# A change to a kernel

A Trainium2 kernel in raw Bass. Each change is traced through the code before it is run; then its result is given, and at the end why.

## The inputs

From the reference program:

~~~python
kernel_name = 'mk_prb_d1_jaxref_r4_ea2a1b'
~~~

The reference program's inputs, by name, type and shape:

~~~text
L0_attn_u: float32 [1, 2048, 1024]
L0_attn_Lambda_ri: float32 [64, 2]
L0_attn_p_ri: float32 [64, 2]
L0_attn_q_ri: float32 [64, 2]
L0_attn_Vc_ri: float32 [64, 64, 2]
L0_attn_Ct_ri: float32 [1, 64, 2]
L0_attn_Bp: float32 [64, 1]
L0_attn_D: float32 [1]
L0_attn_log_step: float32 [1]
L0_ffn_gate_Wq: int32 [2752, 512]
L0_ffn_up_Wq: int32 [2752, 512]
L0_ffn_down_Wq: int32 [1024, 1376]
L0_ffn_gate_scale: float32 [2752, 16]
L0_ffn_gate_zero: float32 [2752, 16]
L0_ffn_up_scale: float32 [2752, 16]
L0_ffn_up_zero: float32 [2752, 16]
L0_ffn_down_scale: float32 [1024, 43]
L0_ffn_down_zero: float32 [1024, 43]
~~~

## The kernel

This version passes the check below. Parts that the changes do not touch are left out, as marked.

~~~python
import numpy as np
import concourse.bass as bass
from concourse import mybir
from contextlib import ExitStack
S, H, I, NS = 2048, 1024, 2752, 64
P = 128
GROUP = 64
CH = 2 * P
NG = I // CH
TAIL = (I - NG * CH) // 2
SB = 512
NB = S // SB
KC = H // P
NT = S // P
# ... lines 15 to 21 stand in the diff
                        lam_d, p_d, q_d, vc_d, ct_d, bp_d, d_d, ls_d,
                        ident_d, flip_d, angle_d, small_d, dft_d, twiddle_d, out_d):
    f32, f16, i32 = mybir.dt.float32, mybir.dt.float16, mybir.dt.int32
    ALU, ACT, AX = mybir.AluOpType, mybir.ActivationFunctionType, mybir.AxisListType
    ctx = ExitStack()
    with ctx:
        def sb(name, shape, dt=f32):
            return ctx.enter_context(nc.sbuf_tensor(name, shape, dt))
        def sem(name):
            return ctx.enter_context(nc.semaphore(name))
        acc = sb("acc", [P, NT, H])
        xh = sb("xh", [P, KC, S], f16)
        xl = sb("xl", [P, KC, S], f16)
        w_gu = [sb(f"w_gu{i}", [P, 2, 2, KC, CH], f16) for i in range(2)]
        w_dn = sb("w_dn", [P, 2, 2, H], f16)
        hh = sb("hh", [P, 2, 2, SB], f16)
        hl = sb("hl", [P, 2, 2, SB], f16)
        sil = sb("sil", [P, 2, SB])
        hf = sb("hf", [P, 2, SB])
        raw = sb("raw", [P, 2, SLAB], i32)
        sz = sb("sz", [P, 2, 2 * SLAB])
        wf = sb("wf", [P, 2, 2 * SLAB])
        ident = sb("ident", [P, P])
        stats = sb("stats", [P, 2, 2, 6])
        mv = sb("mv", [P, NT, 2])
        negm = sb("negm", [P, NT])
        vs = sb("vs", [P, NT])
        rstd = sb("rstd", [P, NT])
        nmr = sb("nmr", [P, NT])
        half = sb("half", [P, 1])
        par = sb("par", [P, 5, 2])
        vcb = sb("vcb", [P, NS, 2])
        bpb = sb("bpb", [P, NS])
        vw = sb("vw", [P, 8])
        sc = sb("sc", [P, 8])
        d_sb = sb("d_sb", [1, 1])
        cs8 = sb("cs8", [P, 2, M8])
# ... lines 59 to 64 stand in the diff
            .rearrange("p (j h) -> p j h", j=4)
        strip = w_gu[1][:, 0, :, :, :].rearrange("p b k c -> p b (k c)")\
            .rearrange("p b (n t) -> p b n t", n=2)
        angle = sz
        kshift = wf
# ... lines 70 to 72 left out
        krow = raw[0:M8, 1, P:2 * P].bitcast(f32)
        pg = [ctx.enter_context(nc.psum_tensor(f"pg{i}", [P, SB], f32)) for i in range(2)]
        pu = [ctx.enter_context(nc.psum_tensor(f"pu{i}", [P, SB], f32)) for i in range(2)]
        po = [ctx.enter_context(nc.psum_tensor(f"po{i}", [P, SB], f32)) for i in range(4)]
        kpad = nc.dram_tensor("kpad", [CH + L], f32, kind="Internal").ap()
        x_in = [sem(f"x_in{j}") for j in range(4 + NB - 1)]
        slab_in = [sem(f"slab_in{j}") for j in range(2)]
        ident_in, par_in, tab_in, kpad_out, kshift_in, out_done = \
            (sem(n) for n in ("ident_in", "par_in", "tab_in", "kpad_out", "kshift_in", "out_done"))
        consts, stat_done, rstd_done, xn_done, xt_done, xhi_done, xlo_done = \
            (sem(n) for n in ("consts", "stat_done", "rstd_done", "xn_done", "xt_done", "xhi_done", "xlo_done"))
        gate_done, up_done, down_done, silu_done, hf_done, hhi_done, hlo_done, acc_done = \
            (sem(n) for n in ("gate_done", "up_done", "down_done", "silu_done", "hf_done", "hhi_done",
                              "hlo_done", "acc_done"))
        wprep_done, whi_done, wlo_done, dve_order = \
            (sem(n) for n in ("wprep_done", "whi_done", "wlo_done", "dve_order"))
        dve_order_loop = sem("dve_order_loop")
        step_done, cauchy_done, s4_read, dft_done, krow_done, kzero_done, kt_done = \
            (sem(n) for n in ("step_done", "cauchy_done", "s4_read", "dft_done", "krow_done",
# ... lines 92 to 102 stand in the diff
        def sz_view(slot, k, tail):
            n = rows(tail) if k >= 4 else P
            w = words(k, tail)
            if k >= 4:
                v = sz[0:n, slot, 0:2 * w].rearrange("p (z w) -> p z w", z=2)
# ... lines 108 to 110 left out
        def wf_view(slot, k, tail, dt=f32):
            n = rows(tail) if k >= 4 else P
            w = words(k, tail)
# ... lines 114 to 118 left out
        def w_flat(slot, k, tail):
            n = rows(tail) if k >= 4 else P
            w = words(k, tail)
            if k >= 4:
                return wf[0:n, slot, 0:2 * w].rearrange("p (a w) -> p a w", a=2)
            return wf[0:n, slot, 0:2 * w].rearrange("p (c w) -> p c w", c=4)
# ... lines 125 to 132 stand in the diff
        def _(sp):
            def load_slab(g, k, tail=False, free=True):
                slot = k % 2
                if free:
                    sp.wait_ge(wprep_done, 6 * g + k - 1)
                n = rows(tail) if k >= 4 else P
                w = words(k, tail)
# ... lines 140 to 145 left out
                else:
                    r = (raw_gate, raw_up, raw_down)[k // 2]
                    z = (sz_gate, sz_up, sz_down)[k // 2]
                    r = r[bass.ds(g, 1), :, (k % 2) * w:(k % 2 + 1) * w].rearrange("g p w -> (g p) w")
                    z = z[bass.ds(g, 1), :, (k % 2) * 2 * w:(k % 2 + 1) * 2 * w].rearrange("g q w -> (g q) w")
# ... lines 151 to 153 left out
            def load_x(b):
                sp.dma_start(acc[:, 4 * b:4 * b + 4, :],
                             x_d[b * SB:(b + 1) * SB, :].rearrange("(j p) h -> p j h", p=P)).then_inc(x_in[3 + b], 16)
# ... lines 157 to 165 left out
            for h2 in range(2):
                for i, src in enumerate((lam_d, p_d, q_d, ct_d)):
                    sp.dma_start(par[h2 * NS:(h2 + 1) * NS, i, :], src).then_inc(par_in, 16)
# ... lines 169 to 180 left out
            sp.wait_ge(wprep_done, 6 * NG + 6)
# ... lines 182 to 188 left out
            sp.dma_start(kpad[0:CH][None, :], zrow[0:1, :]).then_inc(kpad_out, 16)
            sp.wait_ge(krow_done, 1)
            sp.dma_start(kpad[CH:CH + L].rearrange("(b a) -> b a", b=M8), krow).then_inc(kpad_out, 16)
# ... lines 192 to 198 left out
            sp.wait_ge(out_done, 16 * NT)
        @block.gpsimd
        def _(pool):
            pool.memset(half[:, :], -0.5).then_inc(pool_order, 1)
            pool.memset(zrow[:, :], 0.0).then_inc(kzero_done, 1)
            pool.memset(sc[:, 7:8], float(np.e)).then_inc(pool_order, 1)
            pool.wait_ge(pool_order, 2)
            def x_rstd(j):
                pool.wait_ge(stat_done, j + 1)
                pool.tensor_tensor(rstd[:, j:j + 1], vs[:, j:j + 1], half[:, :], ALU.pow).then_inc(pool_order, 1)
                pool.wait_ge(pool_order, j + 3)
                pool.tensor_tensor(nmr[:, j:j + 1], negm[:, j:j + 1], rstd[:, j:j + 1], ALU.mult)\
                    .then_inc(rstd_done, 1)
            def w_low(g, k, parity, tail=False):
                pool.wait_ge(whi_done, 6 * g + k + 1)
                pool.tensor_tensor(w_dest(parity, k, 1, tail), w_flat(k % 2, k, tail), w_dest(parity, k, 0, tail),
                                   ALU.subtract).then_inc(wlo_done, 1)
            def h_low(g, b, t, tail=False):
                n = rows(tail)
# ... lines 218 to 232 stand in the diff
                        if b == 3:
                            w_low(g + 1, 3, 1 - parity, next_tail)
                    h_low(g, b, 1, tail)
                    if not tail and b == 2:
                        w_low(g + 1, 1, 1 - parity, next_tail)
                        w_low(g + 1, 2, 1 - parity, next_tail)
# ... lines 239 to 249 stand in the diff
                for half_turn in range(2):
                    group(2 * it + (LOOP[0] + half_turn), (LOOP[0] + half_turn) % 2)
            group(NG - 1, (NG - 1) % 2, next_tail=True)
            group(NG, NG % 2, tail=True)
        @block.scalar
        def _(act):
# ... lines 256 to 259 left out
            def normalize(j):
                act.wait_ge(rstd_done, j + 1)
                act.wait_ge(x_in[min(j, 3 + j // 4)], 16)
                if j >= 4:
                    act.wait_ge(xt_done, 2 * j - 6)
                act.activation(xn[:, j % 4, :], acc[:, j, :], ACT.Identity, scale=rstd[:, j:j + 1],
                               bias=nmr[:, j:j + 1]).then_inc(xn_done, 1)
            def x_high(j):
                for hf2 in range(2):
                    act.wait_ge(xt_done, 2 * j + hf2 + 1)
# ... lines 270 to 350 stand in the diff
            def x_transpose(j):
                pe.wait_ge(xn_done, j + 1)
                for hf2 in range(2):
                    if j >= 2:
                        pe.wait_ge(xlo_done, 2 * j + hf2 - 3)
                    for kk in range(4):
                        first_h = 2 * P * (2 * hf2 + kk % 2) + kk // 2
# ... lines 358 to 365 stand in the diff
                    pe.wait_ge((silu_done, hf_done)[mat], idx - 1)
                w = w_gu[parity]
                toks = slice(b * SB, (b + 1) * SB)
                for k in range(KC):
# ... lines 370 to 376 stand in the diff
                n = rows(tail)
                pe.wait_ge(hlo_done, 8 * g + 2 * b + 2)
                for d in range(8):
                    st, hd = d // 2, d % 2
                    if not (first and b == 0 and d < 4):
                        pe.wait_ge(acc_done, 32 * g + 8 * b + d - 3)
                    for t in range(2):
                        for hp, wp in ((hh, 0), (hh, 1), (hl, 0)):
                            last = pe.matmul(po[d % 4][:, :], hp[0:n, b % 2, t, st * P:(st + 1) * P],
                                             w_dn[0:n, wp, t, hd * SB:(hd + 1) * SB],
# ... lines 387 to 442 stand in the diff
            for n in range(2):
                for c in range(2):
                    pe.matmul((pg, pu)[n][c][:, :], flip, kshift[:, n, c * SB:(c + 1) * SB],
                              start=True, stop=True).then_inc(flip_done, 1)
            down(NG, NB - 1, True)
            pe.wait_ge(slo_done, 4)
            for st in range(NT):
                for c in range(2):
                    d = 2 * st + c
                    pe.wait_ge(acc_done, 32 * (NG + 1) - 3 + min(d, 3))
                    if d >= 4:
                        pe.wait_ge(conv_added, d - 3)
                    chunks = [k for k in range(KC) if 2 * P * (2 * (k // 4) + k % 2) < (c + 1) * SB]
                    for k in chunks:
                        h0, nib = 2 * P * (2 * (k // 4) + k % 2), (k // 2) % 2
                        t0 = max(c * SB, h0)
                        for xp, sp_ in ((xh, 0), (xh, 1), (xl, 0)):
                            last = pe.matmul(po[d % 4][:, t0 - c * SB:SB], xp[:, k, st * P:(st + 1) * P],
                                             strip[:, sp_, nib, t0 - h0:(c + 1) * SB - h0],
                                             start=(k == 0 and xp is xh and sp_ == 0),
                                             stop=(k == chunks[-1] and xp is xl))
                    last.then_inc(conv_done, 1)
        @block.vector
        def _(dve):
            chain = [0]
            def link(ins):
                chain[0] += 1
                ins.then_inc(dve_order, 1)
                dve.wait_ge(dve_order, chain[0])
            def x_stats(j):
                dve.wait_ge(x_in[min(j, 3 + j // 4)], 16)
                for c in range(2):
                    last = dve.bn_stats(stats[:, j % 2, c, :], acc[:, j, c * SB:(c + 1) * SB])
                link(last)
                link(dve.bn_aggr(mv[:, j, :], stats[:, j % 2, :, :].rearrange("p c s -> p (c s)")))
                link(dve.tensor_scalar(negm[:, j:j + 1], mv[:, j, 0:1], -1.0, None, ALU.mult))
                dve.tensor_scalar(vs[:, j:j + 1], mv[:, j, 1:2], XS ** -2, EPS * XS ** -2, ALU.mult, ALU.add)\
                    .then_inc(stat_done, 1)
            def x_low(j):
                for hf2 in range(2):
                    dst = (slice(None), slice(4 * hf2, 4 * hf2 + 4), slice(j * P, (j + 1) * P))
# ... lines 484 to 496 stand in the diff
                if free:
                    dve.wait_ge(wlo_done, n - 1)
                q = wf_view(slot, k, tail, i32)
                w = wf_view(slot, k, tail)
                r = raw_view(slot, k, tail)
                if k < 4:
                    r = r.rearrange("p (c w) -> p c w", c=2)
                scale, zero = sz_view(slot, k, tail)
                dve.tensor_scalar(q[:, 0], r, 4, 15, ALU.arith_shift_right, ALU.bitwise_and)
                dve.tensor_scalar(q[:, 1], r, 15, None, ALU.bitwise_and).then_inc(dve_order_loop, 1)
                dve.wait_ge(dve_order_loop, 2 * n + 1)
                dve.tensor_tensor(w, q, zero, ALU.subtract).then_inc(dve_order_loop, 1)
                dve.wait_ge(dve_order_loop, 2 * n + 2)
                for nib in range(2):
# ... lines 511 to 525 stand in the diff
                    dve.wait_ge(down_done, 32 * g + 8 * b + d + 1)
                    dve.scalar_tensor_tensor(out=part, in0=po[d % 4][:, :], scalar=1.0 / WS, in1=part,
                                             op0=ALU.mult, op1=ALU.add).then_inc(acc_done, 1)
            def resolvent():
# ... lines 530 to 533 left out
                link(dve.tensor_tensor(t3, vcb[:, :, :].rearrange("p n r -> p r n"),
                                       bpb[:, None, :].broadcast_to((P, 2, NS)), ALU.mult))
                link(dve.tensor_reduce(par[:, 4, :], t3, AX.X, ALU.add))
# ... lines 537 to 540 left out
                for dst, src in ((ar, (3, 2)), (br, (4, 1))):
                    for j in range(2):
                        dve.tensor_copy(dst[:, j:j + 1], par[:, src[j], 0:1])
                for dst, src in ((ai, (3, 2)), (bi, (4, 1))):
                    for j in range(2):
                        last = dve.tensor_copy(dst[:, j:j + 1], par[:, src[j], 1:2])
# ... lines 547 to 551 left out
                for o, (a, b_) in zip(m, ((ar, br), (ai, bi), (ar, bi), (ai, br))):
                    i0, i1 = outer(a, b_)
                    last = dve.tensor_tensor(o, i0, i1, ALU.mult)
# ... lines 555 to 568 left out
                dve.wait_ge(up_done, 8 * NG)
# ... lines 570 to 581 left out
                dve.tensor_tensor(res, res, re, ALU.mult).then_inc(resolvent_done, 1)
            def cauchy_sums():
                dve.wait_ge(cauchy_done, 1)
                sums = pg[0][:, 0:8 * M8].rearrange("p (m j) -> p j m", j=8)
                dve.tensor_copy(e[:, 3:11, :], sums).then_inc(s4_read, 1)
            def roots():
                dve.wait_ge(s4_read, 1)
# ... lines 589 to 591 left out
                mul, add, sub = ALU.mult, ALU.add, ALU.subtract
# ... lines 593 to 613 left out
                link(dve.tensor_tensor(t[10], t[10], t[6], mul))
                dve.tensor_tensor(t[8], r00, t[8], sub)
                link(dve.tensor_tensor(t[10], i00, t[10], sub))
# ... lines 617 to 619 left out
                link(dve.tensor_tensor(t[3], si, t[8], mul))
                dve.tensor_tensor(e[:, 1, :], t[0], t[1], sub)
                link(dve.tensor_tensor(e[:, 2, :], t[2], t[3], add))
                dve.tensor_scalar(e[:, 0, :], e[:, 2, :], -1.0, None, mul).then_inc(roots_done, 1)
            def kernel_columns():
                dve.wait_ge(dft_done, 1)
                y = e[:, 3:5, :].rearrange("p r m -> p (r m)")
                dve.tensor_copy(y, pg[0][:, 0:2 * M8]).then_inc(s4_read, 1)
                dve.wait_ge(s4_read, 2)
                prod = e[:, 5:21, :].rearrange("p a m -> p (a m)").rearrange("p (b i) -> p b i", b=M8)
                link(dve.tensor_tensor(prod, twiddle.rearrange("p (b i) -> p b i", b=M8),
# ... lines 631 to 698 stand in the diff
    ang = np.pi * l / L
    angle = np.stack([np.cos(ang), np.sin(ang)])
    small = np.stack([np.cos(ang).reshape(P, M8), np.sin(ang).reshape(P, M8)], axis=1)
    a = np.arange(P)
    th = 2 * np.pi * np.outer(a, a) / P
    dft = np.stack([np.cos(th), np.sin(th)], axis=1)
    t = a[:, None, None] + P * np.arange(M8)[None, :, None]
    tw = 2 * np.pi * t * np.arange(M8)[None, None, :] / L
    twiddle = np.concatenate([np.cos(tw), -np.sin(tw)], axis=2) / L
    f = np.float32
    return {"ident": np.eye(P, dtype=f), "flip": np.eye(P, dtype=f)[::-1].copy(), "angle": angle.astype(f),
            "small": small.astype(f), "dft": dft.astype(f), "twiddle": twiddle.reshape(P, -1).astype(f)}
# ... lines 711 to 723 stand in the diff
def _down_sz(scale, zero):
    t = np.stack([scale.T, zero.T]).reshape(2, I // GROUP, 2, H // 2)
    t = t.transpose(1, 2, 0, 3).reshape(I // GROUP, 2 * H)
    return t[:4 * NG].reshape(NG, 4, 2 * H), t[4 * NG:]
def kernel(**inputs):
    import concourse.bacc as _bacc
    from concourse.bass_utils import run_bass_kernel_spmd as _run
    a = {k.replace("L0_attn_", "").replace("L0_ffn_", ""): np.asarray(v) for k, v in inputs.items()}
    rg, tg = _proj_words(a["gate_Wq"])
    ru, tu = _proj_words(a["up_Wq"])
    rd, td = _down_words(a["down_Wq"])
# ... lines 735 to 740 stand in the diff
              "tsz_gate": tzg, "tsz_up": tzu, "tsz_down": tzd,
              "lam": a["Lambda_ri"], "p": a["p_ri"], "q": a["q_ri"], "vc": a["Vc_ri"],
              "ct": a["Ct_ri"].reshape(NS, 2), "bp": a["Bp"], "d": a["D"], "ls": a["log_step"]}
    arrays.update(_constants())
    nc = _bacc.Bacc("TRN2", target_bir_lowering=False, num_devices=1)
    feeds, args = {}, []
    for name, arr in arrays.items():
        arr = np.ascontiguousarray(arr)
        feeds[f"in_{name}"] = arr
        args.append(nc.dram_tensor(f"in_{name}", arr.shape, mybir.dt.from_np(arr.dtype), kind="ExternalInput").ap())
# ... lines 751 to 753 left out
    return r.results[0]["out"].reshape(1, S, H)
~~~

## The check

Each version is built for the chip and then run in the instruction-level simulator with its race detector on. The run must end, and the outputs must be finite and agree with the reference within bounds. A version can fail by a data race, a semaphore race, a deadlock, NaN or inf, wrong values, a read of memory that it has not written, or a refusal by the build. The simulator fills memory that was never written with NaN and refuses most reads of bytes that still belong to an earlier tile. The race detector takes semaphore waits and drains, with what follows from them, as order. Queue order serves between TensorE's matmuls and transposes, except in the row-tile case below; on another engine it does not order a compute instruction's write after an earlier compute instruction's read, whatever the distance. It also counts as data races, when nothing orders them, two engines on one PSUM bank and 32-partition quadrant, reads included; two matmuls from different row tiles of one tiling mode into one bank and quadrant; and two Pool instructions in which different Q7 cores both read or both write the same 16 partitions, the cores being counted from each operand's start partition. A wait on an engine's compute instruction covers its earlier compute instructions. Most reads of SBUF or PSUM bytes last written under another tensor's name are refused, padding included.

## Change 1, to the kernel above

~~~diff
--- before.py
+++ after.py
@@ -15,7 +15,8 @@
 SLAB = 512
 L = H
 M8 = L // P
-XS, WS, KS = 2.0 ** 10, 2.0 ** 12, 2.0 ** 12
+XS_LOG = 10
+XS, WS = 2.0 ** XS_LOG, 2.0 ** 12
 EPS = 1e-5
 def s4_plus_int4_swiglu(nc, x_d, raw_gate, raw_up, raw_down, sz_gate, sz_up, sz_down,
                         tail_gate, tail_up, tail_down, tsz_gate, tsz_up, tsz_down,
@@ -59,6 +60,9 @@
         e = sb("e", [P, 24, M8])
         kcol = sb("kcol", [P, M8])
         zrow = sb("zrow", [1, 2 * P])
+        kabs = sb("kabs", [P, M8])
+        kmx = sb("kmx", [P, 1])
+        ksc = sb("ksc", [P, 2], i32)
         xn = w_gu[1][:, :, :, :, :].rearrange("p a b k c -> p (a b k c)").bitcast(f32)\
             .rearrange("p (j h) -> p j h", j=4)
         s4w = w_gu[1][:, :, :, :, :].rearrange("p a b k c -> p (a b k c)").bitcast(f32)\
@@ -92,11 +96,12 @@
                               "kzero_done", "kt_done"))
         resolvent_done, roots_done, kcol_done, flip_done, shi_done, slo_done = \
             (sem(n) for n in ("resolvent_done", "roots_done", "kcol_done", "flip_done", "shi_done", "slo_done"))
+        kabs_done, kscale_done = sem("kabs_done"), sem("kscale_done")
         conv_done, conv_added, pool_order = (sem(n) for n in ("conv_done", "conv_added", "pool_order"))
         def rows(tail):
             return TAIL if tail else P
         def words(k, tail):
-            return 2 * (2 * TAIL) if tail and k < 4 else SLAB
+            return SLAB // 2 if tail and k in (2, 3) else SLAB
         def raw_view(slot, k, tail):
             n = rows(tail) if k >= 4 else P
             return raw[0:n, slot, 0:words(k, tail)]
@@ -125,8 +130,8 @@
         def w_dest(parity, k, part, tail):
             if k >= 4:
                 return w_dn[0:rows(tail), part, :, (k - 4) * SLAB:(k - 3) * SLAB]
-            return w_gu[parity][:, k // 2, part, 4 * (k % 2):4 * (k % 2) + 4, 0:2 * rows(tail)]
-        X_LATER = (((4, 5), (6, 7)), ((8, 9), (10, 11, 12, 13, 14, 15)))
+            return w_gu[parity][:, k // 2, part, 4 * (k % 2):4 * (k % 2) + 4, 0:words(k, tail) // 2]
+        FIRST = 0
         LOOP = (1, NG - 1)
         block = ctx.enter_context(nc.Block())
         @block.sync
@@ -218,15 +223,38 @@
                 pool.wait_ge(hhi_done, 8 * g + 2 * b + t + 1)
                 pool.tensor_tensor(hl[0:n, b % 2, t, :], hf[0:n, t, :], hh[0:n, b % 2, t, :],
                                    ALU.subtract).then_inc(hlo_done, 1)
-            def group(g, parity, first=False, tail=False, next_tail=False):
+            def first_group():
+                for j in range(3):
+                    x_rstd(j)
+                for k in range(4):
+                    w_low(0, k, 0)
+                    x_rstd(k + 3)
+                x_rstd(7)
+                h_low(0, 0, 0)
+                x_rstd(8)
+                h_low(0, 0, 1)
+                x_rstd(9)
+                w_low(0, 4, 0)
+                x_rstd(10)
+                x_rstd(11)
+                h_low(0, 1, 0)
+                x_rstd(12)
+                h_low(0, 1, 1)
+                x_rstd(13)
+                w_low(0, 5, 0)
+                x_rstd(14)
+                x_rstd(15)
+                h_low(0, 2, 0)
+                h_low(0, 2, 1)
+                w_low(1, 0, 1)
+                w_low(1, 1, 1)
+                h_low(0, 3, 0)
+                w_low(1, 2, 1)
+                h_low(0, 3, 1)
+                w_low(1, 3, 1)
+            def group(g, parity, tail=False, next_tail=False):
                 for b in range(NB):
-                    if first and b < 2:
-                        for j in X_LATER[b][0]:
-                            x_rstd(j)
                     h_low(g, b, 0, tail)
-                    if first and b < 2:
-                        for j in X_LATER[b][1]:
-                            x_rstd(j)
                     if not tail:
                         if b == 1:
                             w_low(g + 1, 0, 1 - parity, next_tail)
@@ -239,11 +267,11 @@
                     if b == 0:
                         w_low(g, 4, parity, tail)
                         w_low(g, 5, parity, tail)
-            for j in range(4):
-                x_rstd(j)
-            for k in range(4):
-                w_low(0, k, 0)
-            group(0, 0, first=True)
+                    if tail and b == 2:
+                        pool.wait_ge(kcol_done, 1)
+                        pool.partition_all_reduce(kabs[:, :], kcol[:, :], P, bass.bass_isa.ReduceOp.absmax)\
+                            .then_inc(kabs_done, 1)
+            first_group()
             pool.wait_ge(par_in, 16 * 13)
             pool.tensor_tensor(sc[:, 1:2], sc[:, 7:8], sc[:, 0:1], ALU.pow).then_inc(step_done, 1)
             with pool.Fori(0, (LOOP[1] - LOOP[0]) // 2) as it:
@@ -270,81 +298,102 @@
                     act.activation(xh[:, 4 * hf2:4 * hf2 + 4, j * P:(j + 1) * P],
                                    po[2 * (j % 2) + hf2][:, :].rearrange("p (k s) -> p k s", k=4),
                                    ACT.Copy).then_inc(xhi_done, 1)
-            def x_normalize_high(tiles):
-                for j in tiles[:2]:
-                    normalize(j)
-                for j in tiles:
-                    if j + 2 <= tiles[-1]:
-                        normalize(j + 2)
-                    x_high(j)
-            def w_high(g, k, parity, tail=False, first=False):
+            def w_high(g, k, parity, tail=False):
                 act.wait_ge(wprep_done, 6 * g + k + 1)
-                if not first:
+                if g is not FIRST:
                     if k < 4:
                         act.wait_ge(up_done, 8 * g - 8)
                     else:
                         act.wait_ge(down_done, 32 * g)
                 act.activation(w_dest(parity, k, 0, tail), w_flat(k % 2, k, tail), ACT.Copy)\
                     .then_inc(whi_done, 1)
-            def silu(g, b, t, first, tail):
+            def silu(g, b, t, tail):
                 n = rows(tail)
                 idx = 8 * g + 2 * b + t
                 act.wait_ge(gate_done, idx + 1)
-                if not (first and b == 0):
+                if not (g is FIRST and b == 0):
                     act.wait_ge(hf_done, idx - 1)
                 act.activation(sil[0:n, t, :], pg[t][0:n, :], ACT.Silu, scale=1.0 / (XS * WS))\
                     .then_inc(silu_done, 1)
-            def h_high(g, b, t, first, tail):
+            def h_high(g, b, t, tail):
                 n = rows(tail)
                 act.wait_ge(hf_done, 8 * g + 2 * b + t + 1)
-                if not (first and b < 2):
+                if not (g is FIRST and b < 2):
                     act.wait_ge(down_done, 32 * g + 8 * b - 8)
                 act.activation(hh[0:n, b % 2, t, :], hf[0:n, t, :], ACT.Copy).then_inc(hhi_done, 1)
-            def group(g, parity, first=False, tail=False, next_tail=False):
+            def first_group():
+                for j in (0, 1):
+                    normalize(j)
+                x_high(0)
+                w_high(0, 0, 0)
+                normalize(2)
+                x_high(1)
+                normalize(3)
+                x_high(2)
+                x_high(3)
+                w_high(0, 1, 0)
+                w_high(0, 2, 0)
+                normalize(4)
+                w_high(0, 3, 0)
+                normalize(5)
+                for b in range(3):
+                    for t in range(2):
+                        j = 4 * b + 4 + 2 * t
+                        if t == 0:
+                            normalize(j + 2)
+                        elif b < 2:
+                            normalize(j + 1)
+                            normalize(j + 2)
+                        else:
+                            normalize(j + 1)
+                        x_high(j)
+                        x_high(j + 1)
+                        silu(0, b, t, False)
+                        if b < 2:
+                            h_high(0, b, t, False)
+                        if t == 1 and b < 2:
+                            normalize(j + 3)
+                            w_high(0, 4 + b, 0)
+                h_high(0, 2, 0, False)
+                h_high(0, 2, 1, False)
+                act.wait_ge(xt_done, 2 * NT)
+                w_high(1, 0, 1)
+                w_high(1, 1, 1)
+                silu(0, 3, 0, False)
+                h_high(0, 3, 0, False)
+                w_high(1, 2, 1)
+                silu(0, 3, 1, False)
+                h_high(0, 3, 1, False)
+                w_high(1, 3, 1)
+            def group(g, parity, tail=False, next_tail=False):
                 for b in range(NB):
-                    if first and b < 2:
-                        x_normalize_high(X_LATER[b][0])
-                    silu(g, b, 0, first, tail)
-                    h_high(g, b, 0, first, tail)
-                    if first and b < 2:
-                        x_normalize_high(X_LATER[b][1])
+                    silu(g, b, 0, tail)
+                    h_high(g, b, 0, tail)
                     if not tail:
                         if b == 1:
-                            if first:
-                                act.wait_ge(xt_done, 2 * NT)
                             w_high(g + 1, 0, 1 - parity, next_tail)
                         if b == 3:
                             w_high(g + 1, 3, 1 - parity, next_tail)
-                    silu(g, b, 1, first, tail)
-                    h_high(g, b, 1, first, tail)
+                    silu(g, b, 1, tail)
+                    h_high(g, b, 1, tail)
                     if not tail and b == 2:
                         w_high(g + 1, 1, 1 - parity, next_tail)
                         w_high(g + 1, 2, 1 - parity, next_tail)
                     if b == 0:
-                        w_high(g, 4, parity, tail, first)
-                        w_high(g, 5, parity, tail, first)
-            normalize(0)
-            normalize(1)
-            x_high(0)
-            w_high(0, 0, 0, first=True)
-            normalize(2)
-            x_high(1)
-            normalize(3)
-            x_high(2)
-            x_high(3)
-            for k in range(1, 4):
-                w_high(0, k, 0, first=True)
-            group(0, 0, first=True)
+                        w_high(g, 4, parity, tail)
+                        w_high(g, 5, parity, tail)
+            first_group()
             with act.Fori(0, (LOOP[1] - LOOP[0]) // 2) as it:
                 for half_turn in range(2):
                     group(2 * it + (LOOP[0] + half_turn), (LOOP[0] + half_turn) % 2)
             group(NG - 1, (NG - 1) % 2, next_tail=True)
             group(NG, NG % 2, tail=True)
+            act.wait_ge(kscale_done, 1)
             for n in range(2):
                 for c in range(2):
                     act.wait_ge(flip_done, 2 * n + c + 1)
                     act.activation(strip[:, 0, n, c * SB:(c + 1) * SB], (pg, pu)[n][c][:, :], ACT.Copy,
-                                   scale=KS).then_inc(shi_done, 1)
+                                   scale=ksc[:, 0:1].bitcast(f32)).then_inc(shi_done, 1)
         @block.tensor
         def _(pe):
             pe.wait_ge(ident_in, 16)
@@ -358,8 +407,7 @@
                         last = pe.transpose(po[2 * (j % 2) + hf2][:, kk * P:(kk + 1) * P],
                                             xn[:, j % 4, first_h:first_h + 2 * P - 1:2], ident[:, :])
                     last.then_inc(xt_done, 1)
-            def project(g, b, t, mat, parity, first, tail):
-                n = rows(tail)
+            def project(g, b, t, mat, parity, first):
                 idx = 8 * g + 2 * b + t
                 bank = (pg, pu)[mat][t]
                 if not (first and b == 0):
@@ -370,7 +418,7 @@
                     if first and b == 0 and t == 0 and k % 4 == 0:
                         pe.wait_ge(wlo_done, 2 * mat + k // 4 + 1)
                     for wp, xp in ((0, xh), (0, xl), (1, xh)):
-                        last = pe.matmul(bank[0:n, :], w[:, mat, wp, k, t * n:(t + 1) * n], xp[:, k, toks],
+                        last = pe.matmul(bank[:, :], w[:, mat, wp, k, t * P:(t + 1) * P], xp[:, k, toks],
                                          start=(k == 0 and wp == 0 and xp is xh), stop=(k == KC - 1 and wp == 1))
                 last.then_inc((gate_done, up_done)[mat], 1)
             def down(g, b, tail=False, first=False):
@@ -387,56 +435,89 @@
                                              start=(t == 0 and wp == 0 and hp is hh),
                                              stop=(t == 1 and hp is hl))
                     last.then_inc(down_done, 1)
-            def group(g, parity, first=False, tail=False, between=None):
+            def tail_project(b, piece, parity):
+                t = piece // 2
+                if piece == 1:
+                    bank, mat = pu[b % 2], 1
+                    pe.wait_ge(hf_done, 8 * NG + max(2 * b - 2, b - 1))
+                else:
+                    bank, mat = pg[t], 0
+                    pe.wait_ge(hf_done, 8 * NG + 2 * b + t - 1)
+                for k in range(KC):
+                    for wp, xp in ((0, xh), (0, xl), (1, xh)):
+                        last = pe.matmul(bank[:, :], w_gu[parity][:, mat, wp, k, t * P:(t + 1) * P],
+                                         xp[:, k, b * SB:(b + 1) * SB],
+                                         start=(k == 0 and wp == 0 and xp is xh), stop=(k == KC - 1 and wp == 1))
+                last.then_inc((gate_done, up_done)[mat], 1)
+            def group(g, parity):
                 for b in range(NB):
-                    if first:
-                        pe.wait_ge(xlo_done, 8 * b + 8)
                     for t in range(2):
                         for mat in range(2):
-                            if b == 0 and t == 0 and not first:
+                            if b == 0 and t == 0:
                                 pe.wait_ge(wlo_done, 6 * g + 2 + 2 * mat)
-                            if tail and b >= 2 and t == 0 and mat == 0:
-                                pe.wait_ge(s4_read, b - 1)
-                            project(g, b, t, mat, parity, first, tail)
-                        if first and b < 2:
-                            for j in X_LATER[b][t]:
-                                x_transpose(j)
-                    if between:
-                        between(b)
-                    if b == 0 and not first:
+                            project(g, b, t, mat, parity, False)
+                    if b == 0:
                         down(g - 1, NB - 1)
-                    if b == 1:
-                        pe.wait_ge(wlo_done, 6 * g + 6)
-                        if first:
-                            pe.wait_ge(xlo_done, 2 * NT)
-                    if b >= 1:
-                        down(g, b - 1, tail, first)
+                    else:
+                        if b == 1:
+                            pe.wait_ge(wlo_done, 6 * g + 6)
+                        down(g, b - 1)
+            def first_group():
+                for j in range(4):
+                    x_transpose(j)
+                for b in range(NB):
+                    pe.wait_ge(xlo_done, 8 * b + 8)
+                    for t in range(2):
+                        project(0, b, t, 0, 0, True)
+                        project(0, b, t, 1, 0, True)
+                        if b < 3:
+                            x_transpose(4 * b + 4 + 2 * t)
+                            x_transpose(4 * b + 5 + 2 * t)
+                    if b == 2:
+                        pe.wait_ge(xlo_done, 2 * NT)
+                        pe.wait_ge(wlo_done, 6)
+                        down(0, 0, first=True)
+                        down(0, 1)
+                down(0, 2)
+            def tail_group(parity):
+                for b in range(NB):
+                    for piece in range(3):
+                        if b == 0:
+                            pe.wait_ge(wlo_done, 6 * NG + 2 + 2 * min(piece, 1))
+                        if b >= 2 and piece == 0:
+                            pe.wait_ge(s4_read, b - 1)
+                        tail_project(b, piece, parity)
+                    s4_steps(b)
+                    if b == 0:
+                        down(NG - 1, NB - 1)
+                    else:
+                        if b == 1:
+                            pe.wait_ge(wlo_done, 6 * NG + 6)
+                        down(NG, b - 1, True)
             def s4_steps(b):
                 if b == 1:
                     pe.wait_ge(resolvent_done, 1)
-                    pe.wait_ge(silu_done, 8 * NG + 3)
+                    pe.wait_ge(hf_done, 8 * NG + 3)
                     for m in range(M8):
                         last = pe.matmul(pg[0][:, 8 * m:8 * m + 8], s4w[:, 2, m:L:M8], vw[:, :],
                                          start=True, stop=True)
                     last.then_inc(cauchy_done, 1)
                 if b == 2:
                     pe.wait_ge(roots_done, 1)
-                    pe.wait_ge(silu_done, 8 * NG + 5)
+                    pe.wait_ge(hf_done, 8 * NG + 5)
                     pe.matmul(pg[0][:, 0:2 * M8], dft[:, 0, :], e[:, 1:3, :], start=True, stop=False)
                     pe.matmul(pg[0][:, 0:2 * M8], dft[:, 1, :], e[:, 0:2, :], start=False, stop=True)\
                         .then_inc(dft_done, 1)
                 if b == 3:
                     pe.wait_ge(kcol_done, 1)
-                    pe.wait_ge(silu_done, 8 * NG + 7)
+                    pe.wait_ge(hf_done, 8 * NG + 7)
                     pe.transpose(pg[0][0:M8, 0:P], kcol[:, :], ident[:, :]).then_inc(kt_done, 1)
-            for j in range(4):
-                x_transpose(j)
-            group(0, 0, first=True)
+            first_group()
             with pe.Fori(0, (LOOP[1] - LOOP[0]) // 2) as it:
                 for half_turn in range(2):
                     group(2 * it + (LOOP[0] + half_turn), (LOOP[0] + half_turn) % 2)
             group(NG - 1, (NG - 1) % 2)
-            group(NG, NG % 2, tail=True, between=s4_steps)
+            tail_group(NG % 2)
             pe.wait_ge(kshift_in, 32)
             pe.wait_ge(hf_done, 8 * NG + 8)
             pe.wait_ge(krow_done, 1)
@@ -484,13 +565,6 @@
                     dve.wait_ge(xhi_done, 2 * j + hf2 + 1)
                     dve.tensor_tensor(xl[dst], po[2 * (j % 2) + hf2][:, :].rearrange("p (k s) -> p k s", k=4),
                                       xh[dst], ALU.subtract).then_inc(xlo_done, 1)
-            def x_stats_low(tiles):
-                for j in tiles[:2]:
-                    x_stats(j)
-                for j in tiles:
-                    if j + 2 <= tiles[-1]:
-                        x_stats(j + 2)
-                    x_low(j)
             def w_prep(g, k, tail=False, free=True):
                 slot, n = k % 2, 6 * g + k
                 dve.wait_ge(slab_in[slot], 32 * 3 * g + 32 * (k // 2 + 1))
@@ -511,15 +585,23 @@
                     last = dve.scalar_tensor_tensor(out=w[:, nib], in0=w[:, nib], scalar=WS, in1=scale[:, nib],
                                                     op0=ALU.mult, op1=ALU.mult)
                 last.then_inc(wprep_done, 1)
-            def h_mult(g, b, t, first, tail):
-                n = rows(tail)
+            def tail_h_mult(b, t):
+                dve.wait_ge(up_done, 8 * NG + b + 1)
+                dve.wait_ge(silu_done, 8 * NG + 2 * b + t + 1)
+                dve.wait_ge(hlo_done, 8 * NG + 2 * b + t - 1)
+                for r0, up in ((0, pu[b % 2][64 * t:64 * t + 64, :]), (64, pg[t][TAIL:P, :])):
+                    r1 = r0 + up.shape[0]
+                    last = dve.scalar_tensor_tensor(out=hf[r0:r1, t, :], in0=up, scalar=1.0 / (XS * WS),
+                                                    in1=sil[r0:r1, t, :], op0=ALU.mult, op1=ALU.mult)
+                last.then_inc(hf_done, 1)
+            def h_mult(g, b, t):
                 idx = 8 * g + 2 * b + t
                 dve.wait_ge(up_done, idx + 1)
                 dve.wait_ge(silu_done, idx + 1)
-                if not (first and b == 0):
+                if not (g is FIRST and b == 0):
                     dve.wait_ge(hlo_done, idx - 1)
-                dve.scalar_tensor_tensor(out=hf[0:n, t, :], in0=pu[t][0:n, :], scalar=1.0 / (XS * WS),
-                                         in1=sil[0:n, t, :], op0=ALU.mult, op1=ALU.mult).then_inc(hf_done, 1)
+                dve.scalar_tensor_tensor(out=hf[:, t, :], in0=pu[t][:, :], scalar=1.0 / (XS * WS),
+                                         in1=sil[:, t, :], op0=ALU.mult, op1=ALU.mult).then_inc(hf_done, 1)
             def accumulate(g, b):
                 for d in range(8):
                     part = acc[:, 4 * b + d // 2, (d % 2) * SB:(d % 2 + 1) * SB]
@@ -631,68 +713,101 @@
                                        y[:, None, :].broadcast_to((P, M8, 2 * M8)), ALU.mult))
                 link(dve.tensor_reduce(kcol[:, :], prod, AX.X, ALU.add))
                 dve.tensor_tensor(kcol[0:1, 0:1], kcol[0:1, 0:1], d_sb[:, :], ALU.add).then_inc(kcol_done, 1)
-            def group(g, first=False, tail=False, next_tail=False):
+            def kernel_scale():
+                dve.wait_ge(kabs_done, 1)
+                link(dve.tensor_reduce(kmx[:, :], kabs[:, :], AX.X, ALU.max))
+                link(dve.tensor_scalar(ksc[:, 0:1], kmx[:, :].bitcast(i32), 23, None, ALU.logical_shift_right))
+                link(dve.tensor_scalar(ksc[:, 0:1], ksc[:, 0:1], 24.0, None, ALU.max))
+                dve.tensor_scalar(ksc[:, 1:2], ksc[:, 0:1], -13.0 - XS_LOG, None, ALU.add)
+                link(dve.tensor_scalar(ksc[:, 0:1], ksc[:, 0:1], -1.0, 267.0, ALU.mult, ALU.add))
+                dve.tensor_scalar(ksc[:, :], ksc[:, :], 23, None, ALU.logical_shift_left).then_inc(kscale_done, 1)
+            def first_group():
+                x_stats(0)
+                x_stats(1)
+                w_prep(0, 0, free=False)
+                x_stats(2)
+                x_low(0)
+                x_stats(3)
+                x_low(1)
+                w_prep(0, 1, free=False)
+                x_low(2)
+                x_low(3)
+                w_prep(0, 2)
+                x_stats(4)
+                w_prep(0, 3)
+                for j in range(5, 8):
+                    x_stats(j)
+                for b in range(3):
+                    for t in range(2):
+                        j = 4 * b + 4 + 2 * t
+                        x_low(j)
+                        x_low(j + 1)
+                        h_mult(0, b, t)
+                        for i in range(j + 4, min(j + 6, NT)):
+                            x_stats(i)
+                    if b < 2:
+                        w_prep(0, 4 + b)
+                accumulate(0, 0)
+                w_prep(1, 0)
+                accumulate(0, 1)
+                w_prep(1, 1)
+                h_mult(0, 3, 0)
+                w_prep(1, 2)
+                h_mult(0, 3, 1)
+                w_prep(1, 3)
+                accumulate(0, 2)
+                w_prep(1, 4)
+                w_prep(1, 5)
+            def group(g, next_tail=False):
                 for b in range(NB):
-                    if first and b < 2:
-                        x_stats_low(X_LATER[b][0])
-                    if tail and b == 2:
+                    h_mult(g, b, 0)
+                    if b == 1:
+                        w_prep(g + 1, 1, next_tail)
+                    if b == 3:
+                        w_prep(g + 1, 4, next_tail)
+                    h_mult(g, b, 1)
+                    if b == 0:
+                        accumulate(g - 1, NB - 1)
+                    else:
+                        accumulate(g, b - 1)
+                    w_prep(g + 1, (0, 2, 3, 5)[b], next_tail)
+            def tail_group():
+                for b in range(NB):
+                    if b == 2:
                         roots()
-                    h_mult(g, b, 0, first, tail)
-                    if first and b < 2:
-                        x_stats_low(X_LATER[b][1])
-                    if not tail:
-                        if b == 1:
-                            w_prep(g + 1, 1, next_tail)
-                        if b == 3:
-                            w_prep(g + 1, 4, next_tail)
-                    h_mult(g, b, 1, first, tail)
-                    if tail and b == 1:
+                    tail_h_mult(b, 0)
+                    if b == 3:
+                        kernel_scale()
+                    tail_h_mult(b, 1)
+                    if b == 0:
+                        accumulate(NG - 1, NB - 1)
+                        resolvent()
+                    if b == 1:
                         cauchy_sums()
-                    if tail and b == 2:
+                    if b == 2:
                         kernel_columns()
-                    if tail and b == 3:
+                    if b == 3:
                         dve.wait_ge(kt_done, 1)
                         dve.tensor_copy(krow, pg[0][0:M8, 0:P]).then_inc(krow_done, 1)
-                    if b == 0 and not first:
-                        accumulate(g - 1, NB - 1)
                     if b >= 1:
-                        accumulate(g, b - 1)
-                    if tail and b == 0:
-                        resolvent()
-                    if first and b == 0:
-                        w_prep(0, 4)
-                        w_prep(0, 5)
-                    if not tail:
-                        w_prep(g + 1, (0, 2, 3, 5)[b], next_tail)
-            for j in range(2):
-                x_stats(j)
-            w_prep(0, 0, free=False)
-            x_stats(2)
-            x_low(0)
-            x_stats(3)
-            x_low(1)
-            w_prep(0, 1, free=False)
-            x_low(2)
-            x_low(3)
-            for k in range(2, 4):
-                w_prep(0, k)
-            group(0, first=True)
+                        accumulate(NG, b - 1)
+            first_group()
             with dve.Fori(0, (LOOP[1] - LOOP[0]) // 2) as it:
                 for half_turn in range(2):
                     group(2 * it + (LOOP[0] + half_turn))
             group(NG - 1, next_tail=True)
-            group(NG, tail=True)
+            tail_group()
             for n in range(2):
                 for c in range(2):
                     dve.wait_ge(shi_done, 2 * n + c + 1)
                     dve.scalar_tensor_tensor(out=strip[:, 1, n, c * SB:(c + 1) * SB], in0=(pg, pu)[n][c][:, :],
-                                             scalar=KS, in1=strip[:, 0, n, c * SB:(c + 1) * SB],
+                                             scalar=ksc[:, 0:1].bitcast(f32), in1=strip[:, 0, n, c * SB:(c + 1) * SB],
                                              op0=ALU.mult, op1=ALU.subtract).then_inc(slo_done, 1)
             accumulate(NG, NB - 1)
             for d in range(2 * NT):
                 part = acc[:, d // 2, (d % 2) * SB:(d % 2 + 1) * SB]
                 dve.wait_ge(conv_done, d + 1)
-                dve.scalar_tensor_tensor(out=part, in0=po[d % 4][:, :], scalar=1.0 / (XS * KS), in1=part,
+                dve.scalar_tensor_tensor(out=part, in0=po[d % 4][:, :], scalar=ksc[:, 1:2].bitcast(f32), in1=part,
                                          op0=ALU.mult, op1=ALU.add).then_inc(conv_added, 1)
 def _constants():
     l = np.arange(L)
@@ -711,13 +826,16 @@
 def _proj_words(wq):
     t = wq.T.reshape(4, P, I)
     main = t[:, :, :NG * CH].reshape(4, P, NG, P, 2).transpose(2, 1, 0, 4, 3).reshape(NG, P, 4 * CH)
-    tail = t[:, :, NG * CH:].reshape(4, P, TAIL, 2).transpose(1, 0, 3, 2).reshape(P, 8 * TAIL)
-    return main, tail
+    return main, t[:, :, NG * CH:].reshape(4, P, TAIL, 2)
 def _proj_sz(scale, zero):
     t = np.stack([scale.T, zero.T]).reshape(2, 4, 4, I)
     main = t[..., :NG * CH].reshape(2, 4, 4, NG, P, 2).transpose(3, 2, 1, 0, 5, 4).reshape(NG, 4, 8 * CH)
-    tail = t[..., NG * CH:].reshape(2, 4, 4, TAIL, 2).transpose(2, 1, 0, 4, 3).reshape(4, 16 * TAIL)
-    return main, tail
+    return main, t[..., NG * CH:].reshape(2, 4, 4, TAIL, 2).transpose(1, 2, 0, 3, 4)
+def _tail_tiles(gate, up):
+    gate_like = [a[..., lo:, par] for par in range(2) for a, lo in ((gate, 0), (up, 64))]
+    up_like = [up[..., :64, par] for par in range(2)]
+    return [np.moveaxis(np.concatenate(part, axis=-1), 0, 1).reshape(gate.shape[1], -1)
+            for part in (gate_like, up_like)]
 def _down_words(wq):
     t = wq.T
     return t[:NG * P].reshape(NG, P, H), t[NG * P:]
@@ -735,6 +853,8 @@
     zg, tzg = _proj_sz(a["gate_scale"], a["gate_zero"])
     zu, tzu = _proj_sz(a["up_scale"], a["up_zero"])
     zd, tzd = _down_sz(a["down_scale"], a["down_zero"])
+    tg, tu = _tail_tiles(tg, tu)
+    tzg, tzu = _tail_tiles(tzg, tzu)
     arrays = {"x": a["u"].reshape(S, H), "raw_gate": rg, "raw_up": ru, "raw_down": rd,
               "sz_gate": zg, "sz_up": zu, "sz_down": zd,
               "tail_gate": tg, "tail_up": tu, "tail_down": td,
~~~

### Trace

Step 1. Hunks in order.
- Constants: KS goes and XS_LOG = 10 arrives. New buffers are kabs, kmx, ksc [P,2] i32; new semaphores are kabs_done, kscale_done.
- words() and w_dest get new tail widths. X_LATER becomes FIRST = 0.
- Pool: first_group is written out, and an absmax partition reduce is added in the tail at b == 2.
- ACT: first_group is written out, `first` is replaced by `g is FIRST`, and the strip scale comes from ksc.
- PE: project uses full tiles; tail_project (three pieces), first_group and tail_group are new; s4_steps waits on hf_done.
- DVE: tail_h_mult, kernel_scale, first_group and tail_group are new; the final scales come from ksc.
- Host: _proj_words, _proj_sz and _tail_tiles repack the tail.

Step 2. Host packing. NG = 10 and TAIL = (2752 - 2560)/2 = 96. gate_like per parity is 96 gate + 32 up (64:96), so 256 columns over both parities; [4,P,256] moves to [P,4,256], which is 1024 words, two slabs of 512. up_like is 64 + 64 = 128 columns, 512 words, two slabs of 256. `SLAB // 2 if tail and k in (2, 3)` agrees. w_dest widths are 256 and 128. The scale rows go (4,4,2,cols) to 4 rows of 2048 and 1024, which matches 2w per slab. The tail branch of load_slab is among the left-out lines.

Step 3. tail_h_mult rows. t=0 takes pu[b%2][0:64] into hf[0:64], and pg[0][96:128] into hf[64:96]. t=1 takes pu rows 64:128 and pg[1][96:128]. Each multiply meets sil on the same channels (sil rows 0:96 come from pg rows 0:96). Are two SBUF inputs in different quadrants? No: in0 is PSUM and only sil is in SBUF.

Step 4. Tail banks. Piece 1 waits hf_done 80 + max(2b-2, b-1): 79, 80, 82, 84. pu[0] was last read by h_mult(9,3,0), count 79; pu[1] by count 80; at b=2, pu[0] was read by both t of b=0, count 82. Pieces 0 and 2 wait 80+2b+t-1, for example b=1, t=0: 81, the multiply that read pg[0][96:128], and silu precedes it through silu_done. So the reads and rewrites are ordered.
up_done rises by one per tail b and `up_done, 8 * NG + b + 1` fits that; gate_done keeps two per b.

Step 5. s4 steps in pg[0]. At b=1 hf_done 83 is multiply (1,0), the last reader. Piece 0 of b=2 waits s4_read 1, given by cauchy_sums after multiply (1,1). At b=2: roots precedes tail_h_mult(2,0), so roots_done and hf_done 85 arrive; dft_done then releases kernel_columns, giving s4_read 2 for b=3. At b=3 hf_done 87 precedes the transpose, and krow_done guards the flip matmuls. No cycle appears.

Step 6. Does the first group deadlock? DVE w_prep(0,2) needs wlo 1: Pool w_low(0,0) follows rstd 0..2, and whi 1 needs only wprep 1. ACT normalize(3) needs rstd 4, which follows w_low(0,0). normalize(4) needs stat 5, after w_prep(0,2). w_high(0,3) needs wprep 4, hence wlo 2. normalize(8) needs rstd 9, after h_low(0,0,0), after h_high(0,0,0), which ACT issued earlier. In the middle, w_high(0,4) needs wprep 5, issued after h_mult(0,0,1). At b=2 both h_mults need hlo 3 and 4, already given by b=0,1. h_high(0,2,0) needs down_done 8; down(0,0) needs xlo 32 and wlo 6, and accumulate(0,0) is next on DVE. At the end, accumulate(0,2) meets down(0,2), which needs hlo 6; w_prep(1,5) needs wlo 10, the Pool's w_low(1,3). Every wait is fed.

Step 7. xn lies in w_gu[1]; ACT waits `xt_done, 2 * NT` before w_high(1,0,1), and Pool's w_low follows through whi_done. `g is FIRST` is true only for the integer 0; a loop value is another object, so its waits remain.

Step 8. Pool reduce. kcol_done precedes the read of kcol; kabs is wholly written before kabs_done. DVE waits for it after tail_h_mult(3,0), whose only wait on Pool is hlo 85, given before the reduce. No cycle. The Trainium skill does not say which reduce operations the builder accepts.

Step 9. kernel_scale arithmetic. With E the exponent of the maximum, column 0 becomes 267 - E, a scale 2^(140-E), putting the maximum in 2^13..2^14, within fp16. Column 1 is E - 23, the scale 2^(E-150), the inverse of 2^(140-E)·2^10. The small integers are exact in fp32, and the shifts act on raw bits. The values are right.

Step 10. kernel_scale ordering. Line three, the max, is linked, so its result is visible. Then `dve.tensor_scalar(ksc[:, 1:2], ksc[:, 0:1], -13.0 - XS_LOG, None, ALU.add)` reads column 0 and has neither link nor increment. The very next VectorE instruction, `link(dve.tensor_scalar(ksc[:, 0:1], ksc[:, 0:1], -1.0, 267.0, ALU.mult, ALU.add))`, writes column 0. Does anything lie between? The wait that link issues comes after the writer, not before it. The check states that on an engine other than TensorE queue order does not order a write after an earlier read, whatever the distance. So the read of ksc[:, 0:1] and its overwrite are unordered on every schedule. The shift that follows reads column 1 safely, because the link's wait covers the earlier instruction; this does not help the earlier pair.

Step 11. Remaining users. ACT waits kscale_done before reading column 0; DVE's strip and final scales come after shi_done, which follows kscale_done. Both are ordered. The pointer scale on a Copy activation takes a [P,1] operand, which the Trainium skill's ScalarE tables page allows whichever table is read, though ids such as Copy have their own operand handling.

Step 12. Weighing. First group, tail banks and packing hold up. The one certain fault is the write-after-read on ksc column 0 inside kernel_scale, met near the end of the tail group. The builder's view of the partition reduce and of Copy with a pointer scale is the lesser uncertainty. The forecast is a data race on SBUF.

Verdict before the run: it fails with a data race (chance of passing: 12 in 100).

### Result

The version passed the check.

## Why change 1 passed

A near version deadlocked:

~~~text
DeadlockException: Deadlock detected!
simulate(): machine quiescent with 21 timeline(s) still parked — deadlock:
  core 0 I-1529: parked on SemWait { wait: SyncWait { sync_type: semaphore, id: 118, ant_name: Some("xn_done"), wait_mode: sem_ge_imm, wait_value: Some(14), wait_reg: None }, receive_overhead_ns: 12 }
  core 0 I-347: parked on SemWait { wait: SyncWait { sync_type: semaphore, id: 131, ant_name: Some("whi_done"), wait_mode: sem_ge_imm, wait_value: Some(6), wait_reg: None }, receive_overhead_ns: 35 }
[cut]
~~~

From that version to this one:

~~~diff
--- before.py
+++ after.py
@@ -240,8 +240,9 @@
                 h_low(0, 1, 0)
                 x_rstd(12)
+                h_low(0, 1, 1)
+                x_rstd(13)
                 w_low(0, 5, 0)
-                h_low(0, 1, 1)
-                for j in range(13, NT):
-                    x_rstd(j)
+                x_rstd(14)
+                x_rstd(15)
                 h_low(0, 2, 0)
                 h_low(0, 2, 1)
~~~

The easiest place to break was Pool's hand-written `first_group`. On ACT, the trip b = 1, t = 1 has j = 10. It issues `normalize(11)`, `normalize(12)`, both `x_high`, `silu`, `h_high(0, 1, 1)`, then `normalize(13)`, and only then `w_high(0, 5, 0)`. `normalize(13)` waits rstd_done 14, which only `x_rstd(13)` gives. In the passing version Pool issues `h_low(0, 1, 1)`, `x_rstd(13)`, then `w_low(0, 5, 0)`. h_low's hhi_done 4 comes from an ACT instruction before `normalize(13)`, and stat_done 14 from DVE's `x_stats(13)` after `h_mult(0, 1, 0)`, so both are met.

The near version put `w_low(0, 5, 0)` first. It waits whi_done 6, given by `w_high(0, 5, 0)`, which is stuck behind `normalize(13)`, whose rstd_done 14 is behind that same `w_low`. The message shows both ends: whi_done 6 is Pool's wait, and xn_done 14 is that of `x_transpose(13)` on PE. The middle wait, rstd_done 14, is not in the printed part of the message but follows from the code. The deciding rule comes from the code: an in-order stream must not wait for something that needs its own later instruction.

The trace in hindsight. Step 10 named a data race: `dve.tensor_scalar(ksc[:, 1:2], ksc[:, 0:1], -13.0 - XS_LOG, None, ALU.add)` reads column 0 and the next instruction overwrites it. The printed code has no wait between them, and the passing version keeps the pair. The check's stated rule would make it a race, yet the run passed, so rule and result disagree. The reason is not shown. One possibility, not run, is that the overwriting instruction also reads column 0 and replaces the recorded read. The pass settles nothing about the chip.

Step 10 called the pair unordered on every schedule and step 12 called it the one certain fault; the run reported no race.

Step 6 closed with "Every wait is fed" after `w_high(0,4)`, but never walked `normalize(13)`, `w_high(0, 5, 0)` and `w_low(0, 5, 0)`. Its recounted numbers hold; the tightest trip was missing.

To carry over. When loops on several engines are replaced by hand-written orders, walk every low-part instruction against the other engine's order up to its producer, and check that nothing before that producer needs a later instruction of the waiting engine.
